# A change to a kernel

A Trainium2 kernel in raw Bass. Each change is traced through the code before it is run; then its result is given, and at the end why.

## The inputs

From the reference program:

~~~python
kernel_name = 'mk_conv_seq_d4_conv_nhwc512_r4_6b8c22'
~~~

The reference program's inputs, by name, type and shape:

~~~text
x: float32 [8, 16, 16, 128]
L0_conv_gn_gamma: float32 [128]
L0_conv_gn_beta: float32 [128]
L0_conv_wq: float32 [128, 128]
L0_conv_bq: float32 [128]
L0_conv_wk: float32 [128, 128]
L0_conv_bk: float32 [128]
L0_conv_wv: float32 [128, 128]
L0_conv_bv: float32 [128]
L1_conv_Wq: float32 [128, 16]
L1_conv_bq: float32 [16]
L1_conv_Wk: float32 [128, 16]
L1_conv_bk: float32 [16]
L1_conv_Wv: float32 [128, 128]
L1_conv_bv: float32 [128]
L1_conv_gamma: float32 [1]
L2_conv_Wb: float32 [128, 16]
L2_conv_Wc: float32 [128, 16]
L2_conv_Wd: float32 [128, 128]
L2_conv_gamma: float32 [1]
L3_conv_w_q: float32 [128, 128]
L3_conv_b_q: float32 [128]
L3_conv_w_k: float32 [128, 128]
L3_conv_b_k: float32 [128]
L3_conv_w_v: float32 [128, 128]
L3_conv_b_v: float32 [128]
L3_conv_w_o: float32 [128, 128]
L3_conv_b_o: float32 [128]
~~~

## The kernel

This version passes the check below.

~~~python
import numpy as np
import concourse.bass as bass
from concourse import mybir
from contextlib import ExitStack
IMAGES, SIDE, C = 8, 16, 128
TOK = SIDE * SIDE
TILES = TOK // 128
GROUPS = 16
GN_EPS = 1e-3
DQK = C // 8
HEADS, DH = 8, 16
PSIDE = SIDE // 2
PTOK = PSIDE * PSIDE
HKEY = PTOK // HEADS
KEYS = HKEY * HEADS
STRIPS, STRIP = 4, 32
HALVES = HEADS // STRIPS
HTOK = TOK // HEADS
PAIRS = HEADS // 2
BANKS = 8
MASK_ROWS = STRIP // SIDE + 1
HALF = IMAGES // 2
BIG = float(2 ** 100)
def constants():
    n = np.full(PSIDE, 3.0)
    n[-1] = 2.0
    f = {"ident": np.eye(128), "group_avg": np.kron(np.eye(GROUPS), np.full((C // GROUPS,) * 2, 0.5 * GROUPS / C)),
         "inv_count": np.broadcast_to((1.0 / np.outer(n, n)).reshape(1, PTOK), (128, PTOK))}
    left, right = np.zeros((128, 128)), np.zeros((128, TILES * STRIP))
    rows = np.kron(np.eye(STRIP // SIDE), np.ones((1, SIDE)))
    left[:MASK_ROWS - 1], left[MASK_ROWS - 1] = np.tile(rows, STRIPS), 1.0
    right[:MASK_ROWS - 1], right[MASK_ROWS - 1] = np.tile(rows, TILES) * BIG, -BIG
    b = {"mask_left": left, "mask_right": right}
    return {k: v.astype(np.float32) for k, v in f.items()}, {k: v.astype(np.float32) for k, v in b.items()}
def arrange(i):
    def column(v):
        out = np.zeros((128, 1), np.float32)
        out[:v.shape[0], 0] = v
        return out
    def everywhere(v):
        return np.broadcast_to(v.reshape(1, -1), (128, v.size))
    def strips(w):
        out = np.zeros((w.shape[0], HEADS, STRIP), np.float32)
        out[:, :, 0:DH] = w.reshape(-1, HEADS, DH)
        return out.reshape(w.shape[0], HALVES * 128)
    def pair(k, v):
        both = np.stack([k.reshape(-1, HEADS, DH), v.reshape(-1, HEADS, DH)], axis=2)
        return np.repeat(both[:, :, None], STRIPS, axis=2)
    def strip(w):
        return np.concatenate([w, np.zeros((w.shape[0], STRIP - w.shape[1]), np.float32)], axis=1)
    bq3 = strips(i["L3_conv_b_q"].reshape(1, C)).reshape(HALVES, 128)
    bkv3 = pair(i["L3_conv_b_k"], i["L3_conv_b_v"]).reshape(HEADS, 128).T
    return [
        {"w0q": i["L0_conv_wq"], "w0k": i["L0_conv_wk"], "w0v": i["L0_conv_wv"],
         "gn_gamma": column(i["L0_conv_gn_gamma"]), "gn_beta": column(i["L0_conv_gn_beta"]),
         "bq0": column(i["L0_conv_bq"]), "bk0": column(i["L0_conv_bk"]), "bv0": column(i["L0_conv_bv"]),
         "bq1": column(i["L1_conv_bq"]), "bk1": column(i["L1_conv_bk"]), "bv1": column(i["L1_conv_bv"]),
         "gamma1": everywhere(i["L1_conv_gamma"]), "gamma2": everywhere(i["L2_conv_gamma"]), "bq3": bq3.T},
        {"w1q": strip(i["L1_conv_Wq"]), "w1k": strip(i["L1_conv_Wk"]), "w1v": i["L1_conv_Wv"],
         "w2q": strip(i["L2_conv_Wb"]), "w2k": strip(i["L2_conv_Wc"]), "w2v": i["L2_conv_Wd"]},
        {"w3q": strips(i["L3_conv_w_q"]), "w3o": i["L3_conv_w_o"], "bo3": column(i["L3_conv_b_o"]), "bkv3": bkv3,
         "w3kv": pair(i["L3_conv_w_k"], i["L3_conv_w_v"]).reshape(128, HEADS * 128)},
    ]
def build(nc, x, packs, out):
    f32, bf16 = mybir.dt.float32, mybir.dt.bfloat16
    ALU, ACT, AX = mybir.AluOpType, mybir.ActivationFunctionType, mybir.AxisListType
    x_v = x.rearrange("b (t a) w c -> (a w) b t c", t=TILES)
    out_v = out.rearrange("b (t a) w c -> b (a w) t c", t=TILES)
    ctx = ExitStack()
    with ctx:
        def sb(name, shape, dt=f32):
            return ctx.enter_context(nc.sbuf_tensor(name, shape, dt))
        def sem(name):
            return ctx.enter_context(nc.semaphore(name))
        CONST_F, CONST_B, W0, W12, W3 = range(5)
        packed = [sb(f"packed{n}", [128, ap.shape[1]], bf16 if n == CONST_B else f32) for n, (ap, _) in enumerate(packs)]
        part = {name: packed[n][:, a:b] for n, (_, where) in enumerate(packs) for name, (a, b) in where.items()}
        ident, group_avg, inv_count = part["ident"], part["group_avg"], part["inv_count"]
        mask_l, mask_r = part["mask_left"][0:MASK_ROWS, :], part["mask_right"][0:MASK_ROWS, :]
        x_all = sb("x_all", [128, IMAGES, TILES, C])
        x_in = [x_all[:, g] for g in range(IMAGES)]
        xT = [sb(f"xT{g}", [128, TOK]) for g in range(IMAGES)]
        qT = [sb(f"qT{g}", [128, 2, TOK]) for g in range(IMAGES)]
        v = [sb(f"v{g}", [128, TILES, C]) for g in range(IMAGES)]
        prob = [sb(f"prob{g}", [128, TILES, 512]) for g in range(IMAGES)]
        probT = [sb(f"probT{g}", [128, TILES, 512]) for g in range(IMAGES)]
        negmax = [sb(f"negmax{g}", [128, TILES, HEADS]) for g in range(IMAGES)]
        total = [sb(f"total{g}", [128, TILES]) for g in range(IMAGES)]
        inv = [sb(f"inv{g}", [128, TILES, HEADS]) for g in range(IMAGES)]
        stats = sb("stats", [128, IMAGES, 2, 3])
        means = sb("means", [128, IMAGES])
        spread = sb("spread", [128, IMAGES, 2])
        scale_gn, shift_gn = sb("scale_gn", [128, IMAGES]), sb("shift_gn", [128, IMAGES])
        var_gn, neg_half = sb("var_gn", [128, IMAGES]), sb("neg_half", [128, HALF])
        warm, warm_up = sb("warm", [128, 1]), sb("warm_up", [128, TOK], bf16)
        poolT = [sb(f"poolT{i}", [128, 2, PSIDE, PSIDE]) for i in range(IMAGES // 2)]
        kdiag = [sb(f"kdiag{i}", [128, STRIPS, 2 * HEADS * KEYS]) for i in range(IMAGES // 2)]
        vdiag = [sb(f"vdiag{i}", [128, 2 * HEADS, 2, DH]) for i in range(IMAGES // 2)]
        windows = [probT[g][:, 1, 0:TOK].rearrange("p (t q) -> p t q", t=TILES) for g in range(IMAGES)]
        poolW = [prob[g][:, 0, 0:SIDE * PSIDE].rearrange("p (h w) -> p h w", w=PSIDE) for g in range(IMAGES)]
        oT, y, xb = [qT[g][:, 0, :] for g in range(IMAGES)], x_in, [qT[g][:, 1, :] for g in range(IMAGES)]
        bank = [ctx.enter_context(nc.psum_tensor(f"bank{b}", [128, 512], f32)) for b in range(BANKS)]
        steps = [("norm", 0, 0), ("qk", 0, 4), ("v", 0, 3), ("scores", 0, 3), ("scale", 0, 2), ("probT", 0, 3), ("o", 0, 6)]
        steps += [("qk", 1, 1), ("v", 1, 1), ("scores", 1, 2), ("turn", 1, 2), ("o", 1, 2)]
        steps += [("qk", 2, 1), ("v", 2, 1), ("scores", 2, 3), ("scale", 2, 2), ("probT", 2, 2), ("o", 2, 2)]
        steps += [("pool", 3, 1), ("kv", 3, 3), ("q", 3, 3), ("vd", 3, 1), ("scores3", 3, 1), ("share3", 3, 2), ("probT3", 3, 2),
                  ("xb", 3, 1), ("pv", 3, 1), ("x", 3, 2), ("y", 3, 6)]
        due, start = [], 0
        for n, (kind, layer, distance) in enumerate(steps):
            start += distance
            for g in range(IMAGES):
                if kind not in ("kv", "vd") and (kind, layer) not in (("qk", 1), ("qk", 2)):
                    due.append((start + g, -n, kind, layer, g))
                elif g % 2:
                    due.append((start + g, -n, kind, layer, g - 1))
        sequence = [task[2:] for task in sorted(due)]
        sequence.insert(sequence.index(("qk", 1, 0)), ("setup", 1, 0))
        sequence.insert(sequence.index(("qk", 0, 1)), ("group var", 0, HALF))
        order = [("xT", 0, 0), ("xT", 0, 2)]
        order += [("xT", 0, 4), ("group mean", 0, 0), ("xT", 0, 6), ("group var", 0, 0)]
        order += [("group mean", 0, HALF)]
        parts_of = {"kv": ("kv0", "kv1"), "scores3": ("scores0", "scores1"), "probT3": ("probT0", "probT1"),
                    "norm": (), "scale": (), "turn": (), "pool": (), "setup": (), "xb": (), "share3": ()}
        for step, layer, g in sequence:
            order += [(kind, layer, g) for kind in parts_of.get(step, (step,))]
        place = {tile: n for n, tile in enumerate(order)}
        filled = [sem(f"filled{b}") for b in range(BANKS)]
        drained = [sem(f"drained{b}") for b in range(BANKS)]
        def psum(kind, layer, g=0):
            return bank[place[kind, layer, g] % BANKS]
        def filled_by(kind, layer, g=0):
            return filled[place[kind, layer, g] % BANKS], 1
        def drained_by(kind, layer, g=0):
            return drained[place[kind, layer, g] % BANKS], 1
        def count(kind, layer, g=0):
            return place[kind, layer, g] // BANKS + 1
        def wait_filled(eng, kind, layer, g=0):
            eng.wait_ge(filled[place[kind, layer, g] % BANKS], count(kind, layer, g))
        def wait_drained(eng, kind, layer, g=0):
            eng.wait_ge(drained[place[kind, layer, g] % BANKS], count(kind, layer, g))
        def view(ap, n):
            return ap.rearrange("p (n f) -> p n f", n=n)
        s_packed = [sem(f"packed_loaded{n}") for n in range(len(packs))]
        s_x = [sem(f"x_loaded{g}") for g in range(IMAGES)]
        s_y = sem("y_stored")
        s_warm, s_half, s_zero = sem("warm_up_set"), sem("half_set"), sem("zeros_set")
        s_gated, s_bias = sem("gates_applied"), sem("biases_scaled")
        s_norm, s_moments, s_rstd, s_factors, s_normed = (sem(n) for n in (
            "norm_step", "channel_moments", "inverse_deviations", "norm_factors", "x_normed"))
        s_windows, s_turn = sem("windows_cleared"), sem("window_step")
        s_max, s_inv, s_scaled0, s_scaled1 = (sem(n) for n in ("max_ready", "inv_ready", "prob0_scaled", "prob1_scaled"))
        s_strips_act = sem("kdiag_strips_by_scalar")
        s_pool, s_xb = sem("pool_step"), sem("output_bias_added")
        s_strips, s_max3, s_exp3, s_inv3, s_share3 = (sem(n) for n in (
            "kdiag_strips_by_vector", "max3_ready", "exp3_ready", "inv3_step", "prob3_scaled"))
        def nth(step, layer, g):
            return [(s, l, n) for s, l, n in sequence if s == step].index((step, layer, g)) + 1
        def keys_of(layer):
            return STRIP if layer == 1 else TOK
        def kv_strip(g, k, b):
            at, half = slice(STRIP * b, STRIP * b + STRIP), HEADS // 2
            to = kdiag[g // 2][at, b, :].rearrange("p (j c m) -> p c j m", c=HEADS, m=HKEY)[:, half * k:half * k + half, :, :]
            return to, prob[g + k][at, 1, :].rearrange("p (c j m) -> p c j m", c=half, m=HKEY)
        POOL_STEPS, TURN_STEPS = 5, 3
        DVE_STRIPS = 1
        EARLY, LATE = 2, 2
        block = ctx.enter_context(nc.Block())
        def clear_kdiag(eng, g):
            at = slice(g % 2 * HEADS * KEYS, (g % 2 + 1) * HEADS * KEYS)
            eng.memset(kdiag[g // 2][:, :, at], 0.0).then_inc(s_zero, 1)
        @block.sync
        def _(sp):
            for g in range(0, IMAGES, 4):
                sp.dma_start(x_all[:, g:g + 2], x_v[:, g:g + 2]).then_inc(s_x[g], 16)
            sp.dma_start(packed[W0][:, :], packs[W0][0]).then_inc(s_packed[W0], 16)
            for g in range(IMAGES):
                wait_drained(sp, "y", 3, g)
                sp.dma_start(out_v[g], y[g][:, :, :]).then_inc(s_y, 16)
            sp.wait_ge(s_y, 16 * IMAGES)
        @block.gpsimd
        def _(pool):
            nc.gpsimd.memset(neg_half[:, :], -0.5).then_inc(s_half, 1)
            pool.wait_ge(s_half, 1)
            for g in range(EARLY, IMAGES - LATE):
                clear_kdiag(nc.gpsimd, g)
            for n in range(2):
                wait_drained(pool, "group var", 0, n * HALF)
                at = slice(n * HALF, (n + 1) * HALF)
                nc.gpsimd.tensor_tensor(var_gn[:, at], var_gn[:, at], neg_half[:, :], ALU.pow).then_inc(s_rstd, 1)
            pool.wait_ge(s_packed[W12], 16)
            pool.wait_ge(s_packed[W0], 16)
            for w, gate in (("w1v", "gamma1"), ("w2v", "gamma2")):
                nc.gpsimd.tensor_scalar(part[w], part[w], part[gate], None, ALU.mult).then_inc(s_gated, 1)
            for g in range(IMAGES):
                nc.gpsimd.memset(windows[g], 0.0).then_inc(s_windows, 1)
            for late in range(IMAGES - LATE, IMAGES):
                clear_kdiag(nc.gpsimd, late)
            for i in range(IMAGES // 2):
                nc.gpsimd.memset(vdiag[i][:, :, :, :], 0.0).then_inc(s_zero, 1)
            for step, layer, g in sequence:
                if step == "scale":
                    pool.wait_ge(s_inv, nth("scale", layer, g))
                    p = prob[g][:, 1, 0:keys_of(layer)]
                    nc.gpsimd.tensor_tensor(p, p, inv[g][:, 1, 0:1].broadcast_to([128, keys_of(layer)]), ALU.mult)\
                        .then_inc(s_scaled1, 1)
                if step == "share3":
                    pool.wait_ge(s_inv3, 2 * (g + 1))
                    for t in range(TILES):
                        p = view(prob[g][:, t, :], HEADS)
                        nc.gpsimd.tensor_tensor(p, p, inv[g][:, t, :].unsqueeze(2).broadcast_to([128, HEADS, KEYS]), ALU.mult)\
                            .then_inc(s_share3, 1)
                if step == "xb":
                    wait_filled(pool, "scores1", 3, g)
                    nc.gpsimd.tensor_scalar(xb[g], xT[g][:, :], part["bo3"], None, ALU.add).then_inc(s_xb, 1)
                if step == "pool":
                    wait_drained(pool, "o", 2, g)
                    xi = xT[g][:, :].rearrange("p (h w) -> p h w", w=SIDE)
                    w, p = poolW[g], poolT[g // 2][:, g % 2, :, :]
                    first = g * POOL_STEPS
                    nc.gpsimd.tensor_tensor(w[:, :, :], xi[:, :, 0::2], xi[:, :, 1::2], ALU.add).then_inc(s_pool, 1)
                    pool.wait_ge(s_pool, first + 1)
                    nc.gpsimd.tensor_tensor(w[:, :, 0:PSIDE - 1], w[:, :, 0:PSIDE - 1], xi[:, :, 2::2], ALU.add)\
                        .then_inc(s_pool, 1)
                    pool.wait_ge(s_pool, first + 2)
                    nc.gpsimd.tensor_tensor(p, w[:, 0::2, :], w[:, 1::2, :], ALU.add).then_inc(s_pool, 1)
                    pool.wait_ge(s_pool, first + 3)
                    nc.gpsimd.tensor_tensor(p[:, 0:PSIDE - 1, :], p[:, 0:PSIDE - 1, :], w[:, 2::2, :], ALU.add).then_inc(s_pool, 1)
                    pool.wait_ge(s_pool, first + 4)
                    nc.gpsimd.tensor_tensor(p, p, view(inv_count, PSIDE), ALU.mult).then_inc(s_pool, 1)
        @block.scalar
        def _(act):
            act.dma_start(packed[CONST_F][:, :], packs[CONST_F][0]).then_inc(s_packed[CONST_F], 16)
            for g in range(2, IMAGES, 4):
                act.dma_start(x_all[:, g:g + 2], x_v[:, g:g + 2]).then_inc(s_x[g], 16)
            act.dma_start(packed[W12][:, :], packs[W12][0]).then_inc(s_packed[W12], 16)
            act.dma_start(packed[CONST_B][:, :], packs[CONST_B][0]).then_inc(s_packed[CONST_B], 16)
            act.dma_start(packed[W3][:, :], packs[W3][0]).then_inc(s_packed[W3], 16)
            def normalise(g):
                act.wait_ge(s_factors, 2 * (g // HALF + 1))
                raw = view(psum("xT", 0, g - g % 2)[:, :], 2)[:, g % 2, :] if g < HALF else xT[g][:, :]
                nc.scalar.activation(xT[g][:, :], raw, ACT.Identity, bias=shift_gn[:, g:g + 1], scale=scale_gn[:, g:g + 1])\
                    .then_inc(*(drained_by("xT", 0, g - 1) if g < HALF and g % 2 else (s_normed, 1)))
            def values(layer, g):
                wait_filled(act, "v", layer, g)
                nc.scalar.activation(v[g][:, :, :], view(psum("v", layer, g)[:, 0:TOK], TILES), ACT.Copy)\
                    .then_inc(*drained_by("v", layer, g))
            def queries_keys(layer, g):
                wait_filled(act, "qk", layer, g)
                for n in range(2 * 2):
                    to, ps = qT[g + n // 2][0:DQK, n % 2, :], psum("qk", layer, g)[STRIP * n:STRIP * n + DQK, 0:TOK]
                    if layer == 1:
                        last = nc.scalar.activation(to, ps, ACT.Relu, bias=part[("bq1", "bk1")[n % 2]][0:DQK])
                    else:
                        last = nc.scalar.activation(to, ps, ACT.Copy)
                last.then_inc(*drained_by("qk", layer, g))
            def exponentials(layer, g):
                keys = keys_of(layer)
                act.wait_ge(s_max, nth("scores", layer, g))
                for t in range(TILES):
                    last = nc.scalar.activation(prob[g][:, t, 0:keys], psum("scores", layer, g)[:, keys * t:keys * t + keys],
                                                ACT.Exp, bias=negmax[g][:, t, 0:1], accum_out=total[g][:, t:t + 1])
                last.then_inc(*drained_by("scores", layer, g))
            def kv_strips(g):
                for k in range(2):
                    wait_drained(act, f"kv{k}", 3, g)
                    for b in range(DVE_STRIPS, STRIPS):
                        last = nc.scalar.activation(*kv_strip(g, k, b), ACT.Copy)
                last.then_inc(s_strips_act, 1)
            def queries3(g):
                wait_filled(act, "q", 3, g)
                for a in range(HALVES):
                    last = nc.scalar.activation(qT[g][:, a, :], psum("q", 3, g)[:, TOK * a:TOK * a + TOK], ACT.Identity,
                                                bias=part["bq3"][:, a:a + 1], scale=float(DH) ** -0.5)
                last.then_inc(*drained_by("q", 3, g))
            def values3(g):
                wait_filled(act, "vd", 3, g)
                ps = psum("vd", 3, g)[:, 0:2 * PAIRS * STRIP].rearrange("p (i e) -> p i e", e=STRIP)
                vd = vdiag[g // 2][:, :, :, :].rearrange("p (i two) c e -> p i two c e", two=2)
                for c2 in range(2):
                    for odd in range(2):
                        last = nc.scalar.activation(vd[KEYS * c2:KEYS * c2 + KEYS, :, odd, c2, :],
                                                    ps[KEYS * odd:KEYS * odd + KEYS, :, DH:], ACT.Copy)
                last.then_inc(*drained_by("vd", 3, g))
            act.wait_ge(s_packed[CONST_F], 16)
            nc.scalar.activation(warm[:, :], ident[:, 0:1], ACT.Exp)
            for g in range(HALF, IMAGES, 2):
                wait_filled(act, "xT", 0, g)
                for n in range(2):
                    last = nc.scalar.activation(xT[g + n][:, :], view(psum("xT", 0, g)[:, :], 2)[:, n, :], ACT.Copy)
                last.then_inc(*drained_by("xT", 0, g))
            for step, layer, g in sequence:
                if step == "norm":
                    normalise(g)
                if step == "qk" and layer > 0:
                    queries_keys(layer, g)
                if step == "v":
                    values(layer, g)
                if step == "scores":
                    exponentials(layer, g)
                if step == "probT":
                    wait_filled(act, "probT", layer, g)
                    keys = TILES * keys_of(layer)
                    nc.scalar.activation(probT[g][:, 0, 0:keys], psum("probT", layer, g)[:, 0:keys], ACT.Copy)\
                        .then_inc(*drained_by("probT", layer, g))
                if step == "kv":
                    if g == 0:
                        act.wait_ge(s_zero, IMAGES + IMAGES // 2)
                    kv_strips(g)
                if step == "q":
                    if g == 0:
                        act.wait_ge(s_bias, 2)
                    queries3(g)
                if step == "vd":
                    values3(g)
                if step == "scores3":
                    for t in range(TILES):
                        wait_drained(act, f"scores{t}", 3, g)
                        nc.scalar.activation(prob[g][:, t, :], prob[g][:, t, :], ACT.Exp).then_inc(s_exp3, 1)
                if step == "probT3":
                    for t in range(TILES):
                        wait_filled(act, f"probT{t}", 3, g)
                        nc.scalar.activation(probT[g][:, t, :], psum(f"probT{t}", 3, g)[:, :], ACT.Copy)\
                            .then_inc(*drained_by(f"probT{t}", 3, g))
                if step == "x":
                    wait_filled(act, "x", 3, g)
                    nc.scalar.activation(y[g], view(psum("x", 3, g)[:, 0:TOK], TILES), ACT.Copy).then_inc(*drained_by("x", 3, g))
                if step == "pv":
                    wait_filled(act, "pv", 3, g)
                    nc.scalar.activation(oT[g], psum("pv", 3, g)[:, 0:TOK], ACT.Copy).then_inc(*drained_by("pv", 3, g))
        @block.vector
        def _(dve):
            steps = [0]
            def link(ins):
                ins.then_inc(s_norm, 1)
                steps[0] += 1
                dve.wait_ge(s_norm, steps[0])
            def moments(g):
                (wait_filled if g < HALF else wait_drained)(dve, "xT", 0, g - g % 2)
                raw = view(psum("xT", 0, g - g % 2)[:, :], 2)[:, g % 2, :] if g < HALF else xT[g][:, :]
                nc.vector.bn_stats(stats[:, g, :, :], raw).then_inc(s_moments, 1)
            def deviations(g):
                at = slice(g, g + HALF)
                dve.wait_ge(s_moments, g + HALF)
                link(nc.vector.tensor_scalar(stats[:, at, :, 2], stats[:, at, :, 2], 2.0 / TOK, GN_EPS, ALU.mult, ALU.add))
                wait_filled(dve, "group mean", 0, g)
                link(nc.vector.tensor_reduce(out=means[:, at], in_=psum("group mean", 0, g)[:, 0:2 * HALF].rearrange(
                    "p (g h) -> p g h", h=2), op=ALU.add, axis=AX.X))
                link(nc.vector.tensor_tensor(spread[:, at, :], stats[:, at, :, 1],
                                             means[:, at].unsqueeze(2).broadcast_to([128, HALF, 2]), ALU.subtract))
                link(nc.vector.tensor_tensor(spread[:, at, :], spread[:, at, :], spread[:, at, :], ALU.mult))
                nc.vector.tensor_tensor(spread[:, at, :], spread[:, at, :], stats[:, at, :, 2], ALU.add)\
                    .then_inc(*drained_by("group mean", 0, g))
            def variances(g):
                at = slice(g, g + HALF)
                wait_filled(dve, "group var", 0, g)
                nc.vector.tensor_reduce(out=var_gn[:, at], in_=psum("group var", 0, g)[:, 0:2 * HALF].rearrange("p (g h) -> p g h", h=2),
                                        op=ALU.add, axis=AX.X).then_inc(*drained_by("group var", 0, g))
                dve.wait_ge(s_packed[W0], 16)
                link(nc.vector.tensor_scalar(means[:, at], means[:, at], -1.0, part["gn_gamma"], ALU.mult, ALU.mult))
            def factors(g):
                at = slice(g, g + HALF)
                dve.wait_ge(s_rstd, g // HALF + 1)
                nc.vector.tensor_scalar(scale_gn[:, at], var_gn[:, at], part["gn_gamma"], None, ALU.mult).then_inc(s_factors, 1)
                link(nc.vector.tensor_tensor(shift_gn[:, at], means[:, at], var_gn[:, at], ALU.mult))
                nc.vector.tensor_scalar(shift_gn[:, at], shift_gn[:, at], part["gn_beta"], None, ALU.add).then_inc(s_factors, 1)
            def prepare():
                nc.vector.tensor_scalar(part["bv1"], part["bv1"], part["gamma1"], None, ALU.mult).then_inc(s_bias, 1)
                nc.vector.tensor_scalar(part["bq3"], part["bq3"], float(DH) ** -0.5, None, ALU.mult).then_inc(s_bias, 1)
                dve.wait_ge(s_bias, 2)
            def queries_keys0(g):
                wait_filled(dve, "qk", 0, g)
                ps = psum("qk", 0, g)
                nc.vector.tensor_scalar(qT[g][:, 0, :], ps[:, 0:TOK], part["bq0"], float(C) ** -0.5, ALU.add, ALU.mult)
                nc.vector.tensor_scalar(qT[g][:, 1, :], ps[:, TOK:], part["bk0"], None, ALU.add).then_inc(*drained_by("qk", 0, g))
            def maxima(layer, g):
                wait_filled(dve, "scores", layer, g)
                nc.vector.tensor_reduce(out=negmax[g][:, :, 0], in_=view(psum("scores", layer, g)[:, 0:TILES * keys_of(layer)], TILES),
                                        op=ALU.max, axis=AX.X, negate=True).then_inc(s_max, 1)
            def scale_prob(layer, g):
                wait_drained(dve, "scores", layer, g)
                nc.vector.reciprocal(inv[g][:, :, 0], total[g][:, :]).then_inc(s_inv, 1)
                dve.wait_ge(s_inv, nth("scale", layer, g))
                p = prob[g][:, 0, 0:keys_of(layer)]
                nc.vector.tensor_scalar(p, p, inv[g][:, 0, 0:1], None, ALU.mult).then_inc(s_scaled0, 1)
            def turn_windows(g):
                wait_drained(dve, "scores", 1, g)
                nc.vector.reciprocal(inv[g][:, :, 0], total[g][:, :]).then_inc(s_turn, 1)
                dve.wait_ge(s_turn, TURN_STEPS * g + 1)
                p = prob[g][:, :, 0:STRIP]
                nc.vector.tensor_tensor(p, p, inv[g][:, :, 0:1].broadcast_to([128, TILES, STRIP]), ALU.mult).then_inc(s_turn, 1)
                dve.wait_ge(s_turn, TURN_STEPS * g + 2)
                dve.wait_ge(s_windows, g + 1)
                for s in range(STRIPS):
                    at = slice(STRIP * s, STRIP * s + STRIP)
                    last = nc.vector.transpose(windows[g][at, :, at], p[at])
                last.then_inc(s_turn, 1)
            def update(layer, g):
                wait_filled(dve, "o", layer, g)
                ps = psum("o", layer, g)[:, 0:TOK]
                if layer < 2:
                    last = nc.vector.scalar_tensor_tensor(out=xT[g][:, :], in0=ps, scalar=part[("bv0", "bv1")[layer]],
                                                          in1=xT[g][:, :], op0=ALU.add, op1=ALU.add)
                else:
                    last = nc.vector.tensor_tensor(xT[g][:, :], ps, xT[g][:, :], ALU.add)
                last.then_inc(*drained_by("o", layer, g))
            def scores3(g, t):
                wait_filled(dve, f"scores{t}", 3, g)
                s3 = view(psum(f"scores{t}", 3, g)[:, :], HEADS)
                nc.vector.tensor_reduce(out=negmax[g][:, t, :], in_=s3, op=ALU.max, axis=AX.X, negate=True).then_inc(s_max3, 1)
                dve.wait_ge(s_max3, TILES * g + t + 1)
                nc.vector.tensor_tensor(view(prob[g][:, t, :], HEADS), s3,
                                        negmax[g][:, t, :].unsqueeze(2).broadcast_to([128, HEADS, KEYS]), ALU.add)\
                    .then_inc(*drained_by(f"scores{t}", 3, g))
            def sums3(g):
                dve.wait_ge(s_exp3, TILES * (g + 1))
                nc.vector.tensor_reduce(out=inv[g][:, :, :], in_=prob[g][:, :, :].rearrange("p t (c m) -> p t c m", c=HEADS),
                                        op=ALU.add, axis=AX.X).then_inc(s_inv3, 1)
                dve.wait_ge(s_inv3, 2 * g + 1)
                nc.vector.reciprocal(inv[g][:, :, :], inv[g][:, :, :]).then_inc(s_inv3, 1)
            nc.vector.memset(warm_up[:, :], 0.0).then_inc(s_warm, 1)
            for g in range(EARLY):
                clear_kdiag(nc.vector, g)
            for g in range(HALF):
                moments(g)
            deviations(0)
            moments(HALF)
            variances(0)
            moments(HALF + 1)
            moments(HALF + 2)
            factors(0)
            moments(HALF + 3)
            deviations(HALF)
            variances(HALF)
            factors(HALF)
            for step, layer, g in sequence:
                if step == "qk" and layer == 0:
                    queries_keys0(g)
                if step == "setup":
                    prepare()
                if step == "scores":
                    maxima(layer, g)
                if step == "scale":
                    scale_prob(layer, g)
                if step == "turn":
                    turn_windows(g)
                if step == "o":
                    update(layer, g)
                if step == "kv":
                    if g == 0:
                        dve.wait_ge(s_packed[W3], 16)
                        dve.wait_ge(s_zero, IMAGES + IMAGES // 2)
                    half = HEADS // 2
                    for k in range(2):
                        wait_filled(dve, f"kv{k}", 3, g)
                        bias = part["bkv3"][:, half * k:half * k + half].unsqueeze(2).broadcast_to([128, half, 2 * PTOK])
                        nc.vector.tensor_tensor(view(prob[g + k][:, 1, :], half), view(psum(f"kv{k}", 3, g)[:, :], half), bias,
                                                ALU.add).then_inc(*drained_by(f"kv{k}", 3, g))
                    for k in range(2):
                        wait_drained(dve, f"kv{k}", 3, g)
                        for b in range(DVE_STRIPS):
                            last = nc.vector.tensor_copy(*kv_strip(g, k, b))
                    last.then_inc(s_strips, 1)
                if step == "scores3":
                    for t in range(TILES):
                        scores3(g, t)
                if step == "share3":
                    sums3(g)
                if step == "y":
                    wait_filled(dve, "y", 3, g)
                    wait_drained(dve, "x", 3, g)
                    nc.vector.tensor_tensor(y[g], view(psum("y", 3, g)[:, 0:TOK], TILES), y[g], ALU.add)\
                        .then_inc(*drained_by("y", 3, g))
        @block.tensor
        def _(pe):
            mm, transpose = nc.tensor.matmul, nc.tensor.transpose
            def begin(kind, layer, g=0):
                b, n = place[kind, layer, g] % BANKS, count(kind, layer, g)
                if n > 1:
                    pe.wait_ge(drained[b], n - 1)
                return bank[b]
            def averages(kind, g, of):
                mm(begin(kind, 0, g)[:, 0:2 * HALF], group_avg, of, start=True, stop=True).then_inc(*filled_by(kind, 0, g))
            def image_ready(layer, g):
                if layer == 0 and g < HALF and g % 2:
                    wait_drained(pe, "xT", 0, g - 1)
                elif layer == 0:
                    pe.wait_ge(s_normed, g // 2 + 1 if g < HALF else g - HALF // 2 + 1)
                else:
                    wait_drained(pe, "o", layer - 1, g)
            def project(layer, g):
                image_ready(layer, g)
                ps = begin("qk", layer, g)
                if layer == 0:
                    mm(ps[:, 0:TOK], part["w0q"], xT[g][:, :], start=True, stop=True)
                    last = mm(ps[:, TOK:], part["w0k"], xT[g][:, :], start=True, stop=True)
                else:
                    image_ready(layer, g + 1)
                    for n in range(2 * 2):
                        last = mm(ps[STRIP * n:STRIP * n + STRIP, 0:TOK], part[f"w{layer}" + "qk"[n % 2]], xT[g + n // 2][:, :],
                                  start=True, stop=True)
                last.then_inc(*filled_by("qk", layer, g))
            def values(layer, g):
                image_ready(layer, g)
                ps = begin("v", layer, g)
                for t in range(TILES):
                    last = mm(ps[:, C * t:C * t + C], xT[g][:, 128 * t:128 * t + 128], part[f"w{layer}v"], start=True, stop=True)
                last.then_inc(*filled_by("v", layer, g))
            def score(layer, g):
                wait_drained(pe, "qk", layer, g if layer == 0 else g - g % 2)
                q, k = (qT[g][0:C if layer == 0 else DQK, n, :] for n in range(2))
                ps = begin("scores", layer, g)
                if layer == 1:
                    mm(ps[:, 0:TILES * STRIP], mask_l, mask_r, start=True, stop=False, skip_group_check=True)
                for t in range(TILES):
                    at = slice(128 * t, 128 * t + 128)
                    if layer == 1:
                        for s in range(STRIPS):
                            rows = slice(128 * t + STRIP * s, 128 * t + STRIP * s + STRIP)
                            last = mm(ps[STRIP * s:STRIP * s + STRIP, STRIP * t:STRIP * t + STRIP], q[:, rows], k[:, rows],
                                      start=False, stop=t == TILES - 1, skip_group_check=True)
                    else:
                        last = mm(ps[:, TOK * t:TOK * t + TOK], q[:, at], k, start=True, stop=True)
                last.then_inc(*filled_by("scores", layer, g))
            def turn_prob(layer, g):
                ps = begin("probT", layer, g)
                for t, scaled in enumerate((s_scaled0, s_scaled1)):
                    pe.wait_ge(scaled, nth("scale", layer, g))
                    for k in range(keys_of(layer) // 128):
                        last = transpose(ps[:, TOK * k + 128 * t:TOK * k + 128 * t + 128], prob[g][:, t, 128 * k:128 * k + 128], ident)
                last.then_inc(*filled_by("probT", layer, g))
            def apply(layer, g):
                wait_drained(pe, "v", layer, g)
                if layer == 1:
                    pe.wait_ge(s_turn, TURN_STEPS * (g + 1))
                else:
                    wait_drained(pe, "probT", layer, g)
                vals = v[g]
                ps = begin("o", layer, g)
                for k in range(TILES):
                    if layer == 1:
                        last = mm(ps[:, 128 * k:128 * k + 128], vals[:, k, :], windows[g][:, k, :],
                                  start=True, stop=True)
                    else:
                        last = mm(ps[:, 0:TOK], vals[:, k, :], probT[g][:, 0, TOK * k:TOK * k + TOK], start=k == 0, stop=k == TILES - 1)
                last.then_inc(*filled_by("o", layer, g))
            def keys_values3(g):
                pe.wait_ge(s_pool, (g + 2) * POOL_STEPS)
                half = HEADS // 2
                for k in range(2):
                    ps = begin(f"kv{k}", 3, g)
                    for c in range(half * k, half * k + half):
                        at = 128 * (c % half)
                        last = mm(ps[:, at:at + 2 * PTOK], part["w3kv"][:, 128 * c:128 * c + 128],
                                  poolT[g // 2][:, :, :, :].rearrange("p i h w -> p (i h w)"), start=True, stop=True)
                    last.then_inc(*filled_by(f"kv{k}", 3, g))
            def queries3(g):
                ps = begin("q", 3, g)
                for a in range(HALVES):
                    last = mm(ps[:, TOK * a:TOK * a + TOK], part["w3q"][:, 128 * a:128 * a + 128], xT[g][:, :], start=True, stop=True)
                last.then_inc(*filled_by("q", 3, g))
            def turn_values3(g):
                pe.wait_ge(s_strips, g // 2 + 1)
                ps = begin("vd", 3, g)
                for i in range(2 * PAIRS):
                    last = transpose(ps[:, STRIP * i:STRIP * i + STRIP], kdiag[g // 2][0:STRIP, 0, 128 * i:128 * i + 128],
                                     ident[0:STRIP, 0:STRIP])
                last.then_inc(*filled_by("vd", 3, g))
            def score3(g, t):
                wait_drained(pe, "q", 3, g)
                pe.wait_ge(s_strips, g // 2 + 1)
                pe.wait_ge(s_strips_act, g // 2 + 1)
                ps = begin(f"scores{t}", 3, g)
                for a in range(HALVES):
                    for s in range(STRIPS):
                        j = STRIPS * t + s
                        key = KEYS * (HEADS * (g % 2) + j)
                        last = mm(view(ps[STRIP * s:STRIP * s + STRIP, TOK * a:TOK * a + TOK], STRIPS),
                                  qT[g][:, a, HTOK * j:HTOK * j + HTOK], kdiag[g // 2][:, :, key:key + KEYS], start=True, stop=True)
                last.then_inc(*filled_by(f"scores{t}", 3, g))
            def turn_prob3(g, t):
                pe.wait_ge(s_share3, TILES * g + t + 1)
                ps = begin(f"probT{t}", 3, g)
                for p in range(PAIRS):
                    last = transpose(ps[:, 128 * p:128 * p + 128], prob[g][:, t, 128 * p:128 * p + 128], ident)
                last.then_inc(*filled_by(f"probT{t}", 3, g))
            def apply3(g):
                wait_drained(pe, "vd", 3, g - g % 2)
                ps = begin("pv", 3, g)
                for t in range(TILES):
                    wait_drained(pe, f"probT{t}", 3, g)
                    for p in range(PAIRS):
                        for s in range(STRIPS):
                            at, j = HTOK * (STRIPS * t + s), STRIPS * t + s
                            last = mm(ps[STRIP * p:STRIP * p + STRIP, at:at + HTOK],
                                      vdiag[g // 2][:, HEADS * (g % 2) + j, :, :].rearrange("p c e -> p (c e)"),
                                      probT[g][:, t, 128 * p + STRIP * s:128 * p + STRIP * s + STRIP], start=True, stop=True)
                last.then_inc(*filled_by("pv", 3, g))
            def turn_back(g):
                pe.wait_ge(s_xb, g + 1)
                ps = begin("x", 3, g)
                for t in range(TILES):
                    last = transpose(ps[:, C * t:C * t + C], xb[g][:, 128 * t:128 * t + 128], ident)
                last.then_inc(*filled_by("x", 3, g))
            def out3(g):
                wait_drained(pe, "pv", 3, g)
                ps = begin("y", 3, g)
                for t in range(TILES):
                    last = mm(ps[:, C * t:C * t + C], oT[g][:, 128 * t:128 * t + 128], part["w3o"], start=True, stop=True)
                last.then_inc(*filled_by("y", 3, g))
            def turn_images(g):
                pe.wait_ge(s_x[g], 16)
                ps = begin("xT", 0, g)
                for n in range(2 * TILES):
                    last = transpose(ps[:, 128 * n:128 * n + 128], x_in[g + n // TILES][:, n % TILES, :], ident)
                last.then_inc(*filled_by("xT", 0, g))
            def group_means(g):
                pe.wait_ge(s_moments, g + HALF)
                averages("group mean", g, stats[:, g:g + HALF, :, 1])
            def group_variances(g):
                wait_drained(pe, "group mean", 0, g)
                averages("group var", g, spread[:, g:g + HALF, :])
            def keep_warm(times):
                for _ in range(times):
                    mm(bank[BANKS - 1][:, 0:TOK], warm_up[:, 0:128], warm_up[:, :], start=True, stop=True)
            FIRST = 13
            AFTER = (2, 2, 2, 8, 4)
            pe.wait_ge(s_warm, 1)
            keep_warm(FIRST)
            pe.wait_ge(s_packed[CONST_F], 16)
            turn_images(0)
            keep_warm(AFTER[0])
            turn_images(2)
            turn_images(4)
            keep_warm(AFTER[1])
            group_means(0)
            turn_images(6)
            keep_warm(AFTER[2])
            group_variances(0)
            keep_warm(AFTER[3])
            group_means(HALF)
            keep_warm(AFTER[4])
            pe.wait_ge(s_packed[W0], 16)
            for step, layer, g in sequence:
                if step == "qk":
                    if layer == 1 and g == 0:
                        pe.wait_ge(s_packed[W12], 16)
                        pe.wait_ge(s_gated, 2)
                    project(layer, g)
                if step == "group var":
                    group_variances(g)
                if step == "v":
                    values(layer, g)
                if step == "scores":
                    if layer == 1 and g == 0:
                        pe.wait_ge(s_packed[CONST_B], 16)
                    score(layer, g)
                if step == "probT":
                    turn_prob(layer, g)
                if step == "o":
                    apply(layer, g)
                if step in ("q", "kv") and g == 0:
                    pe.wait_ge(s_packed[W3], 16)
                if step == "kv":
                    keys_values3(g)
                if step == "q":
                    queries3(g)
                if step == "vd":
                    turn_values3(g)
                if step == "scores3":
                    for t in range(TILES):
                        score3(g, t)
                if step == "probT3":
                    for t in range(TILES):
                        turn_prob3(g, t)
                if step == "pv":
                    apply3(g)
                if step == "x":
                    turn_back(g)
                if step == "y":
                    out3(g)
def kernel(**inputs):
    import numpy as _np
    import ml_dtypes as _mld
    import concourse.bacc as _bacc
    from concourse import mybir as _mybir
    from concourse.bass_utils import run_bass_kernel_spmd as _run
    nc = _bacc.Bacc("TRN2", target_bir_lowering=False, num_devices=1)
    inputs = {k: _np.asarray(v) for k, v in inputs.items()}
    arrays = {"in_x_dram": _np.ascontiguousarray(inputs["x"])}
    groups = [*constants(), *arrange(inputs)]
    packs = []
    for n, group in enumerate(groups):
        where, at = {}, 0
        for name, a in group.items():
            where[name] = (at, at + a.shape[1])
            at += a.shape[1]
        a = _np.ascontiguousarray(_np.concatenate(list(group.values()), axis=1))
        if n == 1:
            a = a.astype(_mld.bfloat16)
        arrays[f"in_pack{n}_dram"] = a
        packs.append((nc.dram_tensor(f"in_pack{n}_dram", a.shape, _mybir.dt.from_np(a.dtype), kind="ExternalInput").ap(), where))
    x = nc.dram_tensor("in_x_dram", inputs["x"].shape, _mybir.dt.float32, kind="ExternalInput").ap()
    out = nc.dram_tensor("out_0_dram", (IMAGES, SIDE, SIDE, C), _mybir.dt.float32, kind="ExternalOutput").ap()
    build(nc, x, packs, out)
    r = _run(nc, [arrays], core_ids=[0])
    return r.results[0]["out_0_dram"]
~~~

## The check

Each version is built for the chip and then run in the instruction-level simulator with its race detector on. The run must end, and the outputs must be finite and agree with the reference within bounds. A version can fail by a data race, a semaphore race, a deadlock, NaN or inf, wrong values, a read of memory that it has not written, or a refusal by the build. The simulator fills memory that was never written with NaN and refuses most reads of bytes that still belong to an earlier tile. The race detector takes semaphore waits and drains, with what follows from them, as order. Queue order serves between TensorE's matmuls and transposes, except in the row-tile case below; on another engine it does not order a compute instruction's write after an earlier compute instruction's read, whatever the distance. It also counts as data races, when nothing orders them, two engines on one PSUM bank and 32-partition quadrant, reads included; two matmuls from different row tiles of one tiling mode into one bank and quadrant; and two Pool instructions in which different Q7 cores both read or both write the same 16 partitions, the cores being counted from each operand's start partition. A wait on an engine's compute instruction covers its earlier compute instructions. Most reads of SBUF or PSUM bytes last written under another tensor's name are refused, padding included.

## Change 1, to the kernel above

~~~diff
--- before.py
+++ after.py
@@ -148,7 +148,7 @@
         s_norm, s_moments, s_rstd, s_factors, s_normed = (sem(n) for n in (
             "norm_step", "channel_moments", "inverse_deviations", "norm_factors", "x_normed"))
         s_windows, s_turn = sem("windows_cleared"), sem("window_step")
-        s_max, s_inv, s_scaled0, s_scaled1 = (sem(n) for n in ("max_ready", "inv_ready", "prob0_scaled", "prob1_scaled"))
+        s_max, s_inv, s_scaled = (sem(n) for n in ("max_ready", "inv_ready", "prob_scaled"))
         s_strips_act = sem("kdiag_strips_by_scalar")
         s_pool, s_xb = sem("pool_step"), sem("output_bias_added")
         s_strips, s_max3, s_exp3, s_inv3, s_share3 = (sem(n) for n in (
@@ -198,11 +198,6 @@
             for i in range(IMAGES // 2):
                 nc.gpsimd.memset(vdiag[i][:, :, :, :], 0.0).then_inc(s_zero, 1)
             for step, layer, g in sequence:
-                if step == "scale":
-                    pool.wait_ge(s_inv, nth("scale", layer, g))
-                    p = prob[g][:, 1, 0:keys_of(layer)]
-                    nc.gpsimd.tensor_tensor(p, p, inv[g][:, 1, 0:1].broadcast_to([128, keys_of(layer)]), ALU.mult)\
-                        .then_inc(s_scaled1, 1)
                 if step == "share3":
                     pool.wait_ge(s_inv3, 2 * (g + 1))
                     for t in range(TILES):
@@ -380,8 +375,8 @@
                 wait_drained(dve, "scores", layer, g)
                 nc.vector.reciprocal(inv[g][:, :, 0], total[g][:, :]).then_inc(s_inv, 1)
                 dve.wait_ge(s_inv, nth("scale", layer, g))
-                p = prob[g][:, 0, 0:keys_of(layer)]
-                nc.vector.tensor_scalar(p, p, inv[g][:, 0, 0:1], None, ALU.mult).then_inc(s_scaled0, 1)
+                p = prob[g][:, :, 0:TOK]
+                nc.vector.tensor_tensor(p, p, inv[g][:, :, 0:1].broadcast_to([128, TILES, TOK]), ALU.mult).then_inc(s_scaled, 1)
             def turn_windows(g):
                 wait_drained(dve, "scores", 1, g)
                 nc.vector.reciprocal(inv[g][:, :, 0], total[g][:, :]).then_inc(s_turn, 1)
@@ -523,8 +518,8 @@
                 last.then_inc(*filled_by("scores", layer, g))
             def turn_prob(layer, g):
                 ps = begin("probT", layer, g)
-                for t, scaled in enumerate((s_scaled0, s_scaled1)):
-                    pe.wait_ge(scaled, nth("scale", layer, g))
+                pe.wait_ge(s_scaled, nth("scale", layer, g))
+                for t in range(TILES):
                     for k in range(keys_of(layer) // 128):
                         last = transpose(ps[:, TOK * k + 128 * t:TOK * k + 128 * t + 128], prob[g][:, t, 128 * k:128 * k + 128], ident)
                 last.then_inc(*filled_by("probT", layer, g))
~~~

### Trace

1. The diff, hunk by hunk.
- Hunk 1: `s_scaled0` and `s_scaled1` become one semaphore, `s_scaled`.
- Hunk 2: the GpSimd "scale" block goes, with its multiply of `prob[g][:, 1, 0:256]`, its increment of `s_scaled1` and its wait `pool.wait_ge(s_inv, nth("scale", layer, g))`.
- Hunk 3: `scale_prob` on VectorE multiplies both tiles, `prob[g][:, :, 0:TOK]`, by a broadcast of `inv[g][:, :, 0:1]`, and increments `s_scaled`.
- Hunk 4: `turn_prob` waits once on `s_scaled` before its four transposes.

2. Counts of `s_scaled`. "scale" exists for layers 0 and 2, where `keys_of` is 256, equal to `TOK`. `nth` gives 1 to 8 for layer 0 and 9 to 16 for layer 2. VectorE alone increments, once per "scale" step, in sequence order. Can `turn_prob` wait on something issued later? Layer 0 has "scale" at 12+g and "probT" at 15+g; layer 2 has 36+g and 38+g. The producer always stands earlier, and each value has one meaning. One semaphore fewer is allocated.

3. The new instruction. Operands are SBUF fp32, shape [128, 2, 256], all starting at partition 0. `turn_windows` uses the same form with `STRIP` columns, and the later dims step inside the row. Are the bytes written? `exponentials` writes `prob[g][:, t, 0:256]` and `total[g][:, t]` for t = 0, 1, and `wait_drained(dve, "scores", layer, g)` covers them. `reciprocal(inv[g][:, :, 0], ...)` writes both entries, and `dve.wait_ge(s_inv, nth(...))` separates it from the multiply. The transposes read `prob[g][:, t, 0:256]` behind `s_scaled`, so values and order hold for them.

4. What the removed GpSimd wait carried. GpSimd no longer learns anything of VectorE between `wait_drained(pool, "group var", ...)` and the "pool" step. What it does before the loop: the `neg_half` memset, the `pow` instructions, gates, `windows` memsets, `clear_kdiag`, `vdiag` memsets. None stood behind the removed wait, since the loop follows them. The first loop step is now "pool", which writes `poolW[g]`, that is `prob[g][:, 0, 0:128]`, behind `wait_drained(pool, "o", 2, g)`. That drain follows `apply`, which follows the "probT" drain, the transposes and `s_scaled`. The write is ordered after the VectorE multiply and the transposes.

5. What the removed increment carried. `s_scaled1` told TensorE that every earlier GpSimd instruction had finished. The earlier ones and their other waits:
- The `pow` results: `dve.wait_ge(s_rstd, ...)`.
- Gated `w1v`, `w2v`: `pe.wait_ge(s_gated, 2)` before ("qk", 1, 0) at 23, ahead of ("v", 1, 0).
- `windows[g]`, `probT[g][:, 1, 0:256]`: `dve.wait_ge(s_windows, g + 1)`, then `s_turn` to TensorE.
- `kdiag`, `vdiag`: `wait_ge(s_zero, 12)` on ScalarE and VectorE at "kv" g = 0. Increments: 2 from VectorE, 4 + 2 + 4 from GpSimd, 12 in all, so only the full set meets the wait.
Each write has its own wait.

6. GpSimd's reads before the loop. The gates read `part["gamma1"]` and `part["gamma2"]` in `packed[W0]`. `prepare` on VectorE writes `bv1` and `bq3`, other columns, and only reads `gamma1`. No write meets those reads. Does `prepare` have `packed[W0]`? `variances` waits on `s_packed[W0]`, unchanged.

7. Chains from VectorE through GpSimd to TensorE. Before, TensorE learned VectorE's `s_inv` by that route; now `s_scaled` comes from a later VectorE instruction and covers it. Chains from GpSimd to itself: did the "scale" block order an earlier GpSimd instruction before a later one on the same bytes? "pool" touches `xT`, `prob`, `poolT`, `inv_count`; "xb" touches `xT`, `qT`, `bo3`; "share3" touches `prob`, `inv`. The pre-loop instructions touch `neg_half`, `var_gn`, `kdiag`, `vdiag`, `windows`, `w1v`, `w2v` and the gammas. The byte sets are disjoint.

8. The Q7 rule: a race arises where nothing orders two Pool instructions in which different cores both read or both write the same 16 partitions, counted from each operand's start partition. Every GpSimd operand here is a full 128-partition slice starting at 0, so core k keeps partitions 16k to 16k+15 in every instruction. New neighbours (`vdiag` memset, then the first "pool" add) keep that mapping.

9. DMA-loaded data that GpSimd reads. `inv_count` lies in `packed[CONST_F]`. TensorE waits on `s_packed[CONST_F]`, and GpSimd's wait on the "group var" drain follows from TensorE's matmul, so it is ordered. `bo3` lies in `packed[W3]`: `wait_filled(pool, "scores1", 3, g)` follows TensorE's `s_packed[W3]` wait at "kv" g = 0.

10. Later writers of the bytes the new multiply reads and writes.
- `inv[g][:, :, 0]` is rewritten by `turn_windows` on VectorE, and queue order does not order a write after a read. It waits `wait_drained(dve, "scores", 1, g)`. That follows `score(1, g)`, issued on TensorE after `turn_prob(0, g)` (15+g against 25+g), whose `s_scaled` wait fires on completion of the multiply. The write is ordered.
- `prob[g][:, t, 0:32]` is rewritten by layer 1 `exponentials` behind `s_max`, behind the same filled bank; the chain is the same.
- Layer 2: `prob[g + k][:, 1, :]` is written by VectorE at "kv" behind `wait_filled(dve, f"kv{k}", 3, g)`. "pool" is at 41+g and "kv" for pair g at 44+g+1; `keys_values3` comes after `turn_prob(2, g + 1)` at 39+g. For g = 0 that is 45 against 39, for g = 6 it is 51 against 45. Covered.
- `sums3` rewrites `inv[g]` behind `s_exp3`, which follows `score3`, later still on TensorE.

11. Does GpSimd running freer cause a hang or a stray increment? Its loop waits are now "pool", "share3" and "xb" only, in unchanged order, a subset of the earlier waits. `s_inv` keeps one incrementer and one waiter, both VectorE, and each wait directly follows its increment. `order` and the bank numbering do not change, as "scale" has no PSUM tile. In `turn_prob`, `begin` still precedes the wait, and both precede the first transpose.

12. `windows[g]` against layers 0 and 2. The "probT" copy writes `probT[g][:, 0, 0:512]`, and `windows[g]` is `probT[g][:, 1, 0:256]`, so the memset needs no order with it. The layer 3 write of `probT[g][:, 1, :]` follows `s_share3` from GpSimd.

13. Weighing. No step ends in a fault. The riskiest access is the lost order from GpSimd's early memsets and gates to their readers, closed by `s_windows`, `s_gated` and `s_zero` at 12. The riskiest new access is the VectorE read of `inv[g][:, :, 0:1]` and in-place write of `prob[g][:, 1, 0:256]`, closed before by `dve.wait_ge(s_inv, ...)` and after by `pe.wait_ge(s_scaled, nth("scale", layer, g))`. The arithmetic is the same fp32 product. The version is expected to pass.

Verdict before the run: it passes the check (chance of passing: 93 in 100).

### Result

The version failed with a data race.

~~~text
RaceCondition: Single-core race (core 0)
READ(packed3) without proper synchronization with prior op WRITE(packed3) that updates packed_loaded3 to 16, but this READ only waited on packed_loaded3 >= 0. The prior op is SDMA packets on HWDGE queue of Activation (qActDynamicHW) engines 0,1,2,3,4,5,6,7,8,9,10,11,12,13,14,15 (#3 on engine 0).
Prior Instruction I-227 : ACT DMACopy out=[dt.float32@packed3_set:[[384, 128], [1, 384]]] in=[dt.float32@in_pack3_dram_set:[[384, 128], [1, 384]]] queue=qActDynamicHW mode=Copy oob_is_err=True cce_op=AluOpType.bypass single_packet=False ant_dge_precooked=True  update:S[packed_loaded3]+=16
Current Instruction I-1324 :  PE Matmult wait:S[drained2]>=5 out=[dt.float32@bank2_set:[[512, 128], [1, 128]]] in=[dt.float32@packed3_set+64:[[384, 128], [1, 128]], dt.float32@xT0_set:[[256, 128], [1, 128]]] start_tensor_calc=True stop_tensor_calc=True tile_size=(128, 128) tile_position=(0, 0) 
~~~

## Trying a fix

Matmult I-1324 reads `packed3` from column 64 with `xT0`: past the 32 columns each of `w1q` and `w1k` lies `w1v`, so this is `values(1, 0)`. The prior write I-227 is the load of `W12`; the read has waited only for `packed_loaded3` >= 0. Step 5 misorders the tasks. ("qk", 1, 0) is queued under image 1 at 22 + 1 = 23 with -n = -7, and ("v", 1, 0) at 23 with -8, so "v" sorts first. TensorE's waits on `s_packed[W12]` and `s_gated` stand in "qk", too late. Until now the `s_scaled1` wait in `turn_prob` covered GpSimd's earlier load wait and gates; removing that GpSimd multiply and wait exposed the gap. A repair must put both waits before the first of the two tasks. Guarding both kinds does so without restoring the GpSimd multiply.

~~~diff
--- before.py
+++ after.py
@@ -637,8 +637,8 @@
             pe.wait_ge(s_packed[W0], 16)
             for step, layer, g in sequence:
+                if step in ("qk", "v") and layer == 1 and g == 0:
+                    pe.wait_ge(s_packed[W12], 16)
+                    pe.wait_ge(s_gated, 2)
                 if step == "qk":
-                    if layer == 1 and g == 0:
-                        pe.wait_ge(s_packed[W12], 16)
-                        pe.wait_ge(s_gated, 2)
                     project(layer, g)
                 if step == "group var":
~~~

Both waits now precede `values(1, 0)`, so the load and the two GpSimd gates are ordered before `w1v` is read; later readers of `packed3` follow on TensorE. No deadlock arises: the gates depend only on loads and the two "group var" drains, all earlier. The counts stay at 16 and 2, and the repeated wait is harmless. The other pre-loop GpSimd writes keep `s_windows` and the full 12 of `s_zero`. A second hidden order is the remaining risk, and seems small. Chance of passing: 94 in 100.

The patched version passed the check.

The run confirms that waiting before `values(1, 0)` closes the race; the patched version was not run on a chip. It cures the fault and keeps the merged multiply; the two waits repeated under "qk" are redundant. "Must put both waits" is too strong: `pe.wait_ge(s_gated, 2)` alone follows GpSimd's load wait. The gates also follow `pool.wait_ge(s_half, 1)`, and `var_gn` is kept by `s_rstd`, not `s_windows` or `s_zero`.

## Why change 1 failed

A wait orders only what its engine issues after it, and what follows from that on other engines. The passing kernel had the same late waits; a GpSimd increment meant for `prob` also passed on that engine's load wait and gate multiplies.

The Trainium skill, "DMA: Bandwidth & Descriptors", states that only the full semaphore count shows the data landed. `values(1, 0)` no longer waits for that count, directly or through another engine, so the order is missing on the chip too. Whether timing hides it there was not tried.

The trace in hindsight. Step 5 reached the right place and closed it falsely with `s_gated`: the time 23 was right, but ("v", 1, 0) is also due at 23. The second sort key in `due` is `-n`, so at a tie the later entry of `steps` goes first. Writing out both tuples would have shown it.

Step 5 also listed GpSimd's instructions but not its waits, so `pool.wait_ge(s_packed[W12], 16)` was not counted as passed on to TensorE. Step 9 checked DMA-loaded data for GpSimd's reads alone. Step 13 named the lost order as the riskiest point but repeated the false closure.

To carry over. When an increment from another engine is removed, list the reads, the writes and the waits it passed on. For each one that still matters, check that another wait, direct or through other engines, precedes the first access that needs it in the computed sequence. Where the sequence comes from a sort, write out the full keys for steps due at the same time.
